# A change to a kernel

A Trainium2 kernel in raw Bass. Each change is traced through the code before it is run; then its result is given, and at the end why.

## The inputs

From the reference program:

~~~python
kernel_name = 'mk_macaron_d2_jaxref_r8_055f7f'
~~~

The reference program's inputs, by name, type and shape:

~~~text
L0_attn_x: float32 [4, 512, 128]
L0_attn_w_qkv: float32 [128, 384]
L0_attn_w_proj: float32 [128, 128]
L0_attn_b_proj: float32 [128]
L0_ffn_g1: float32 [128]
L0_ffn_Wq: float32 [128, 128]
L0_ffn_Wdkv: float32 [128, 64]
L0_ffn_Wuk: float32 [64, 128]
L0_ffn_Wuv: float32 [64, 128]
L0_ffn_Wo: float32 [128, 128]
L0_ffn_g2: float32 [128]
L0_ffn_gate_w: float32 [128, 8]
L0_ffn_w1: float32 [8, 128, 256]
L0_ffn_w2: float32 [8, 256, 128]
L1_attn_ln1_g: float32 [4, 128]
L1_attn_ln1_b: float32 [4, 128]
L1_attn_Wq: float32 [4, 128, 256]
L1_attn_bq: float32 [4, 256]
L1_attn_Wk: float32 [4, 128, 256]
L1_attn_bk: float32 [4, 256]
L1_attn_w_g: float32 [4, 256, 1]
L1_attn_Wp: float32 [4, 256, 256]
L1_attn_bp: float32 [4, 256]
L1_attn_Wf: float32 [4, 256, 128]
L1_attn_bf: float32 [4, 128]
L1_attn_ln2_g: float32 [4, 128]
L1_attn_ln2_b: float32 [4, 128]
L1_attn_W1: float32 [4, 128, 512]
L1_attn_b1: float32 [4, 512]
L1_attn_W2: float32 [4, 512, 128]
L1_attn_b2: float32 [4, 128]
L1_ffn_Wr: float32 [8, 128]
L1_ffn_Wqkv: float32 [8, 128, 384]
L1_ffn_Wo: float32 [8, 128, 128]
~~~

## The kernel

This version passes the check below. Parts that the changes do not touch are left out, as marked.

~~~python
from contextlib import ExitStack
import numpy as np
import concourse.bass as bass
from concourse import mybir
P = 128
B = 4
N = 512
D = 128
NT = N // P
TILES = B * NT
H = 16
HD = D // H
QUADS = H // 4
SLOT = 64
EXPERTS = 8
EXP_DIM = 256
DEPTH = 4
ADIM = 256
HID = 512
MEXP = 8
MK = 64
ROT = 64
NEG = -1.0e30
ALU = mybir.AluOpType
ACT = mybir.ActivationFunctionType
# ... lines 26 to 28 left out
AX = mybir.AxisListType
class Signal:
    def __init__(self, sem, per):
        self.sem, self.per = sem, per
    def __call__(self, b, k):
        return b * self.per + k
class Chain:
    def __init__(self, eng, sem, per):
        self.eng, self.sem, self.per, self.n, self.b = eng, sem, per, 0, 0
    def start(self, b):
        self.b, self.n = b, 0
    def __call__(self, ins):
        ins.then_inc(self.sem, 1)
        self.n += 1
    def wait(self):
        self.eng.wait_ge(self.sem, self.b * self.per + self.n)
    def wait_apart(self, go):
        self.wait()
        self.eng.sem_inc(go, 1)
    def end(self):
        assert self.n == self.per, (self.sem.name, self.n)
def take_semaphore(nc, ctx, name):
    handle = nc.alloc_semaphore(name)
    ctx.callback(lambda: nc.clear_and_free_semaphores([handle]))
    return handle
def end_module(nc):
    nc.all_engine_barrier()
class Kernel:
    pass
def open_buffers(nc, ctx, k):
    def sb(name, shape, dt=F32):
        return ctx.enter_context(nc.sbuf_tensor(name, shape, dt))
    k.x = sb("x", [P, TILES, D])
    k.y = sb("y", [P, TILES, D])
    k.ident = sb("ident", [P, P])
    k.identb = sb("identb", [P, P], BF16)
    k.mask_qk = sb("mask_qk", [P, P], BF16)
    k.mask_kq = sb("mask_kq", [P, P], BF16)
    k.half = sb("half", [P, TILES])
    k.w_mla = sb("w_mla", [P, 3 * D])
    k.w_mla_out = sb("w_mla_out", [P, D])
    k.w_att = sb("w_att", [P, 3 * D])
    k.w_att_out = sb("w_att_out", [P, D])
    k.b_att = sb("b_att", [P, D])
    k.bank = [ctx.enter_context(nc.psum_tensor(f"bank{i}", [P, 512], F32)) for i in range(8)]
def setup(nc, k, a):
    with ExitStack() as ctx:
        ctx.callback(end_module, nc)
        def sb(name, shape, dt=F32):
            return ctx.enter_context(nc.sbuf_tensor(name, shape, dt))
        def sem(name):
            return take_semaphore(nc, ctx, name)
        wdkv = sb("wdkv", [P, 64])
        wukv = sb("wukv", [64, 2 * D])
        wdkvT = sb("wdkvT", [64, P])
        g1 = sb("g1", [P, 1])
        loaded, weights, consts, ident_ok, step, ps, evac, done = (
            sem(n) for n in ("x_loaded", "weights_loaded", "consts_made", "ident_made", "setup_step",
                             "fold_ps", "fold_sb", "fold_done"))
        with nc.Block() as block:
            @block.sync
            def _(sp):
                sp.dma_start(wdkv[:, :], a["L0_ffn_Wdkv"]).then_inc(weights, 16)
                sp.dma_start(wukv[:, 0:D], a["L0_ffn_Wuk"]).then_inc(weights, 16)
                sp.dma_start(wukv[:, D:2 * D], a["L0_ffn_Wuv"]).then_inc(weights, 16)
                sp.dma_start(g1[:, :], a["L0_ffn_g1"].rearrange("(p o) -> p o", o=1)).then_inc(weights, 16)
                sp.dma_start(k.w_mla[:, 0:D], a["L0_ffn_Wq"]).then_inc(weights, 16)
                sp.dma_start(k.w_mla_out[:, :], a["L0_ffn_Wo"]).then_inc(weights, 16)
                sp.dma_start(k.w_att[:, :], a["L0_attn_w_qkv"]).then_inc(weights, 16)
                sp.dma_start(k.w_att_out[:, :], a["L0_attn_w_proj"]).then_inc(weights, 16)
                sp.dma_start(k.b_att[:, :], a["L0_attn_b_proj"].partition_broadcast(P)).then_inc(weights, 16)
                sp.wait_ge(loaded, 16)
                sp.wait_ge(weights, 16 * 9)
            @block.scalar
            def _(act):
                act.dma_start(k.x[:, :, :], a["L0_attn_x"].rearrange("b (t p) d -> p (b t) d", p=P)).then_inc(loaded, 16)
            @block.gpsimd
            def _(pool):
                pool.memset(k.ident[:, :], 0.0).then_inc(consts, 1)
                pool.memset(k.mask_qk[:, :], 0.0).then_inc(consts, 1)
                pool.memset(k.mask_kq[:, :], 0.0).then_inc(consts, 1)
                pool.memset(k.half[:, :], -0.5).then_inc(consts, 1)
                pool.wait_ge(consts, 4)
                pool.affine_select(out=k.ident[:, :], in_=k.ident[:, :], compare_op=ALU.not_equal, fill=1.0,
                                   base=0, pattern=[[-1, P]], channel_multiplier=1).then_inc(ident_ok, 1)
                pool.affine_select(out=k.mask_qk[:, :], in_=k.mask_qk[:, :], compare_op=ALU.is_ge, fill=NEG,
                                   base=0, pattern=[[-1, P]], channel_multiplier=1).then_inc(ident_ok, 1)
                pool.affine_select(out=k.mask_kq[:, :], in_=k.mask_kq[:, :], compare_op=ALU.is_ge, fill=NEG,
                                   base=0, pattern=[[1, P]], channel_multiplier=-1).then_inc(ident_ok, 1)
                pool.wait_ge(ident_ok, 3)
                pool.tensor_copy(k.identb[:, :], k.ident[:, :]).then_inc(consts, 1)
            @block.tensor
            def _(pe):
                pe.wait_ge(ident_ok, 3)
                pe.wait_ge(weights, 16 * 9)
                pe.transpose(k.bank[0][0:64, 0:P], wdkv[:, :], k.ident[:, :]).then_inc(ps, 1)
                pe.wait_ge(evac, 1)
                pe.matmul(k.bank[1][:, 0:2 * D], wdkvT[:, :], wukv[:, :], start=True, stop=True).then_inc(ps, 1)
            @block.vector
            def _(dve):
                dve.wait_ge(ps, 1)
                dve.tensor_copy(wdkvT[:, :], k.bank[0][0:64, 0:P]).then_inc(evac, 1)
                dve.wait_ge(weights, 16 * 9)
                dve.tensor_scalar(k.w_mla[:, 0:D], k.w_mla[:, 0:D], g1[:, 0:1], HD ** -0.5,
                                  ALU.mult, ALU.mult).then_inc(done, 1)
                dve.tensor_scalar(k.w_att[:, 0:D], k.w_att[:, 0:D], HD ** -0.5, None, ALU.mult).then_inc(done, 1)
                dve.wait_ge(ps, 2)
                dve.tensor_scalar(k.w_mla[:, D:3 * D], k.bank[1][:, 0:2 * D], g1[:, 0:1], None,
                                  ALU.mult).then_inc(done, 1)
def attention(nc, k, name, causal):
    with ExitStack() as ctx:
        ctx.callback(end_module, nc)
        def sb(n, shape, dt=F32):
            return ctx.enter_context(nc.sbuf_tensor(f"{name}_{n}", shape, dt))
        def sem(n):
            return take_semaphore(nc, ctx, f"{name}_{n}")
        def signal(n, per):
            return Signal(sem(n), per)
        w_in, w_out = (k.w_mla, k.w_mla_out) if causal else (k.w_att, k.w_att_out)
        eps = 1e-5
        stats = sb("stats", [P, TILES, 6])
        mv = sb("mv", [P, TILES, 2])
        half2 = sb("half2", [P, 2, TILES])
        var = sb("var", [P, 2, TILES])
        scale = sb("scale", [P, 2, TILES])
        h = sb("h", [P, NT, D])
        hT = sb("hT", [P, N])
        qk32 = sb("qk32", [P, NT, 2, D])
        v_new = sb("v_new", [P, NT, D])
        rest = sb("rest", [P, NT, 2, D])
        hi = sb("hi", [P, NT, 2, D], BF16)
        mid = sb("mid", [P, NT, 2, D], BF16)
        lo = sb("lo", [P, NT, 2, D], BF16)
        q_parts = sb("q_parts", [P, NT, H, SLOT], BF16)
        k_parts = sb("k_parts", [P, NT, H, SLOT], BF16)
        v_ones = sb("v_ones", [P, NT, H, 32])
        qT_max = sb("qT_max", [P, 2, N], BF16)
        qT = sb("qT", [P, 2, 2, N], BF16)
        kT = sb("kT", [P, 2, 4, N], BF16)
        negmax = sb("negmax", [P, H, NT])
        nm_rest = sb("nm_rest", [P, H, NT])
        nm_hi = sb("nm_hi", [P, H, NT], BF16)
        nm_mid = sb("nm_mid", [P, H, NT], BF16)
        probs = sb("probs", [P, 2, 4, NT * N])
        oT = sb("oT", [P, 2, N])
        rsum = sb("rsum", [P, 2, NT, 4])
        o = sb("o", [P, NT, D])
        oTn = sb("oTn", [P, N])
        bank = k.bank
        TQ = bank[0][:, 0:256].bitcast(BF16)
        TK = bank[0][:, 256:512].bitcast(BF16)
        S1 = [bank[1], bank[2]]
        AV = bank[3]
        S2 = [bank[4], bank[5], bank[6]]
        X = bank[7]
        XQ = bank[7][:, 0:256].bitcast(BF16)
        if causal:
            at = {0: 0, 1: 512, 3: 896, 2: 1024}
            rounds = [r for j in range(4) for r in ([(j, 0, 0)], [(j, 1, 0), (j, 3, 384)])]
            rounds[4:4] = [[(0, 2, 0), (1, 2, 256)]]
            rounds.append([(2, 2, 0), (3, 2, 256)])
        else:
            at = {kt: 512 * kt for kt in range(NT)}
            rounds = [[(j, kt, 0)] for j in range(4) for kt in range(NT)]
        R = len(rounds)
        assert QUADS * R % 3 == 1
        PAIRS = H // 2
        def q_from(kt):
            return P * kt if causal else 0
        def keys(t):
            return P * (t + 1) if causal else N
        s_go, s_init, s_var, s_scale = sem("pool_go"), sem("init"), sem("var_done"), sem("scale_done")
        s_aggr = sem("aggr_done")
        h_ready = signal("h_ready", 1)
        hT_ps = signal("hT_ps", 1)
        hT_sb = signal("hT_sb", 1)
        qkv_ps = signal("qkv_ps", NT)
        qk_sb = signal("qk_sb", NT)
        v_sb = signal("v_sb", NT)
        v_placed = signal("v_placed", 1)
        hi_sb = signal("hi_sb", 1)
        s_stats = sem("stats_done")
        rest_sb = signal("rest_sb", 2)
        parts_placed = signal("parts_placed", 1)
        mid_sb = signal("mid_sb", 1)
        turned_max = signal("turned_max", PAIRS)
        q_max_sb = signal("q_max_sb", PAIRS)
        k_sb = signal("k_sb", PAIRS)
        max_ps = signal("max_ps", PAIRS * 2 * NT)
        max_read = signal("max_read", PAIRS * 2 * NT)
        max_part = signal("max_part", 3 * PAIRS)
        max_rows = signal("max_rows", PAIRS)
        turned_q = signal("turned_q", PAIRS)
        q_sb = signal("q_sb", PAIRS)
        score_ps = signal("score_ps", QUADS * R)
        probs_sb = signal("probs_sb", QUADS * R)
        av_ps = signal("av_ps", QUADS)
        av_sb = signal("av_sb", QUADS)
        turned_o = signal("turned_o", QUADS)
        sum_inv = signal("sum_inv", QUADS)
        o_sb = signal("o_sb", QUADS)
        oT_ps = signal("oT_ps", 1)
        oT_sb = signal("oT_sb", 1)
        proj_ps = signal("proj_ps", 1)
        out_sb = signal("out_sb", 2)
        def fronts(d, g):
            a, b = 2 * g, 2 * g + 1
            return ([("turn_max", d, a)] + [("max", d, a, t) for t in range(NT)] +
                    [("turn_max", d, b), ("max_rows", d, a), ("max", d, b, 0), ("max", d, b, 1), ("turn_q", d, a),
                     ("max", d, b, 2), ("max", d, b, 3), ("max_rows", d, b)])
        def prep(d):
            return [("h", d)] + [("qkv", d, t) for t in range(NT)] + [("split", d)]
        def after(d, g):
            return [("av", d, g, kt) for kt in range(NT)] + [("o", d, g)]
        def merged(a, b):
            a, end = a[:-4], a[-4:]
            out, n = [], 0
            for i, step in enumerate(a):
                out.append(step)
                while n < len(b) and n * len(a) < (i + 1) * len(b):
                    out.append(b[n])
                    n += 1
            return out + b[n:] + end
        def beside(d, g, side):
            side = side[:LATE] + [("turn_q", d, 2 * g + 1)] + side[LATE:]
            out = []
            for r in range(R):
                out.append(("score", d, g, r))
                take = -(-len(side) // (R - r))
                out += side[:take]
                side = side[take:]
            return out
        LATE = 3
        quads = [beside(0, g, merged(fronts(0, g + 1), after(0, g - 1) if g else [])) for g in range(2)]
        tail = after(0, QUADS - 1) + [("turn_o", 0), ("proj", 0)]
        prologue = prep(0) + [("place", 0), ("place_v", 0)] + fronts(0, 0) + quads[0]
        steady = (quads[1] + beside(0, 2, merged(fronts(0, 3) + prep(1), after(0, 1))) +
                  beside(0, 3, after(0, 2)[:LATE] + [("place", 1)] + merged(fronts(1, 0), after(0, 2)[LATE:])) +
                  beside(1, 0, merged(fronts(1, 1), tail[:NT] + [("place_v", 1)] + tail[NT:])))
        epilogue = (quads[1] + beside(0, 2, merged(fronts(0, 3), after(0, 1))) +
                    beside(0, 3, after(0, 2)) + tail)
        phases = (("first", prologue), ("loop", steady), ("last", epilogue))
        in_x = ("h", "qkv", "turn_q", "o", "turn_o", "proj")
        assert [s for s in prologue if s[0] in in_x][-1] == ("turn_q", 0, 2)
        assert [s for s in steady if s[0] in in_x][-1] == ("turn_q", 1, 2)
        def run(eng, does):
            for phase, steps in phases:
                if phase == "loop":
                    with eng.Fori(0, B - 1) as b:
                        play(b, steps, does, prologue, 0)
                else:
                    play(0 if phase == "first" else B - 1, steps, does,
                         [] if phase == "first" else steady, 0 if phase == "first" else 1)
        def play(b, steps, does, before, shift):
            last = [(s[0], s[1] - shift) + s[2:] for s in before if s[0] in in_x][-1:]
            for s in steps:
                if s[0] in does:
                    does[s[0]](b + s[1], *s[2:], **({"x_was": (b, last[0] if last else None)}
                                                    if s[0] in in_x and does is PE_DOES else {}))
                if s[0] in in_x:
                    last = [s]
        PE_DOES = {}
        def wait_x_free(eng, x_was):
            b, s = x_was
            if s is None:
                return
            b = b + s[1]
            if s[0] == "h":
                eng.wait_ge(hT_sb.sem, hT_sb(b, 1))
            elif s[0] == "qkv":
                eng.wait_ge(v_sb.sem, v_sb(b, s[2] + 1))
            elif s[0] == "turn_q":
                eng.wait_ge(q_sb.sem, q_sb(b, s[2] + 1))
            elif s[0] == "o":
                eng.wait_ge(o_sb.sem, o_sb(b, s[2] + 1))
            elif s[0] == "turn_o":
                eng.wait_ge(oT_sb.sem, oT_sb(b, 1))
            elif s[0] == "proj":
                eng.wait_ge(out_sb.sem, out_sb(b, 1))
        with nc.Block() as block:
            @block.sync
            def _(sp):
                sp.nop()
            @block.gpsimd
            def _(pool):
                pool.memset(half2[:, :, :], -0.5).then_inc(s_init, 1)
                pool.wait_ge(s_init, 1)
                for i, tiles in enumerate((slice(0, NT), slice(NT, TILES))):
                    pool.wait_ge(s_var, i + 1)
                    pool.tensor_tensor(scale[:, :, tiles], var[:, :, tiles], half2[:, :, tiles],
                                       ALU.pow).then_inc(s_scale, 1)
                    if i == 0:
                        pool.memset(kT[:, :, :, :], 0.0).then_inc(s_init, 1)
                pool.memset(v_ones[:, :, :, :], 0.0).then_inc(s_init, 1)
                pool.wait_ge(s_init, 3)
                pool.memset(v_ones[:, :, :, HD:HD + 1], 1.0).then_inc(s_init, 1)
                def wait_apart(s, value):
                    pool.wait_ge(s.sem, value)
                    pool.sem_inc(s_go, 1)
                def place_v_step(b):
                    wait_apart(v_sb, v_sb(b, NT))
                    wait_apart(av_ps, av_ps(b, 0)) if not isinstance(b, int) or b > 0 else None
                    pool.tensor_copy(v_ones[:, :, :, 0:HD],
                                     v_new[:, :, :].rearrange("p t (h e) -> p t h e", e=HD)).then_inc(v_placed.sem, 1)
                def max_rows_step(b, p):
                    hs = slice(2 * p, 2 * p + 2)
                    def rows(i):
                        return q_parts[:, :, hs, 48 + i].rearrange("p t h -> p h t")
                    wait_apart(max_read, max_read(b, 8 * (p + 1)))
                    pool.tensor_copy(nm_hi[:, hs, :], negmax[:, hs, :]).then_inc(max_part.sem, 1)
                    pool.wait_ge(max_part.sem, max_part(b, 3 * p + 1))
                    pool.tensor_tensor(nm_rest[:, hs, :], negmax[:, hs, :], nm_hi[:, hs, :],
                                       ALU.subtract).then_inc(max_part.sem, 1)
                    pool.tensor_copy(rows(0), nm_hi[:, hs, :])
                    wait_apart(max_part, max_part(b, 3 * p + 2))
                    pool.tensor_copy(nm_mid[:, hs, :], nm_rest[:, hs, :]).then_inc(max_part.sem, 1)
                    pool.wait_ge(max_part.sem, max_part(b, 3 * p + 3))
                    pool.tensor_tensor(rows(2), nm_rest[:, hs, :], nm_mid[:, hs, :], ALU.subtract)
                    pool.tensor_copy(rows(1), nm_mid[:, hs, :]).then_inc(max_rows.sem, 1)
                run(pool, { "place_v": place_v_step, "max_rows": max_rows_step})
            @block.scalar
            def _(act):
                def h_step(b):
                    act.wait_ge(hT_ps.sem, hT_ps(b, 1))
                    act.copy(hT[:, :], X[:, :]).then_inc(hT_sb.sem, 1)
                def qkv_step(b, t):
                    act.wait_ge(qkv_ps.sem, qkv_ps(b, t + 1))
                    act.copy(qk32[:, t, :, :].rearrange("p s d -> p (s d)"), X[:, 0:2 * D]).then_inc(qk_sb.sem, 1)
                    act.copy(v_new[:, t, :], X[:, 2 * D:3 * D]).then_inc(v_sb.sem, 1)
                def turn_max_step(b, p):
                    g, i = p // 2, 2 * (p % 2)
                    act.wait_ge(turned_max.sem, turned_max(b, p + 1))
                    if isinstance(b, int) and b == 0 and p == 0:
                        act.wait_ge(s_init, 2)
                    if not (isinstance(b, int) and b == 0 and g < 2):
                        act.wait_ge(score_ps.sem, score_ps(b, R * (g - 1)))
                        act.wait_ge(max_ps.sem, max_ps(b, 8 * (p - 1)))
                    act.copy(qT_max[:, p % 2, :], TQ[:, :]).then_inc(q_max_sb.sem, 1)
                    act.copy(kT[0:64, g % 2, i, :], TK[0:64, :])
                    act.copy(kT[64:128, g % 2, i + 1, :], TK[64:128, :]).then_inc(k_sb.sem, 1)
                def score_step(b, g, r):
                    n = R * g + r
                    act.wait_ge(score_ps.sem, score_ps(b, n + 1))
                    if r == 0 and not (isinstance(b, int) and b == 0 and g < 2):
                        act.wait_ge(av_ps.sem, av_ps(b, g - 1))
                    j, kt = rounds[r][0][:2]
                    if causal and kt == 2:
                        dst = probs[:, g % 2, j:j + 2, at[2]:at[2] + 256]
                        src = S2[n % 3][:, :].rearrange("p (j q) -> p j q", j=2)
                    else:
                        dst = probs[:, g % 2, j, at[kt]:at[kt] + N]
                        src = S2[n % 3][:, :]
                    act.activation(dst, src, ACT.Exp).then_inc(probs_sb.sem, 1)
                def av_step(b, g, kt):
                    if kt < NT - 1:
                        return
                    act.wait_ge(av_ps.sem, av_ps(b, g + 1))
                    act.copy(oT[:, g % 2, :], AV[:, :]).then_inc(av_sb.sem, 1)
                def turn_o_step(b):
                    act.wait_ge(oT_ps.sem, oT_ps(b, 1))
                    act.copy(oTn[:, :], X[:, :]).then_inc(oT_sb.sem, 1)
                run(act, {"h": h_step, "qkv": qkv_step, "turn_max": turn_max_step, "score": score_step,
                          "av": av_step, "turn_o": turn_o_step})
            @block.vector
            def _(dve):
                def variances(i, tiles):
                    for t in tiles:
                        ins = dve.bn_stats(stats[:, t, :], k.x[:, t, :])
                    ins.then_inc(s_stats, 1)
                    dve.wait_ge(s_stats, i + 1)
                    for t in tiles:
                        ins = dve.bn_aggr(mv[:, t, :], stats[:, t, :])
                    ins.then_inc(s_aggr, 1)
                    dve.wait_ge(s_aggr, i + 1)
                    own = slice(tiles[0], tiles[-1] + 1)
                    dve.tensor_scalar(var[:, 0, own], mv[:, own, 1], eps, None, ALU.add)
                    dve.tensor_scalar(var[:, 1, own], mv[:, own, 1], 1.0 + 1e-6 if causal else 1.0,
                                      1e-6 * eps if causal else eps, ALU.mult, ALU.add).then_inc(s_var, 1)
                variances(0, range(NT))
                dve.memset(q_parts[:, :, :, 51:SLOT], 0.0)
                dve.memset(k_parts[:, :, :, 51:SLOT], 0.0)
                dve.memset(k_parts[:, :, :, 48:51], 1.0)
                def h_step(b):
                    first = isinstance(b, int) and b == 0
                    dve.wait_ge(s_scale, 1 if first else 2)
                    for t in range(NT):
                        tok = k.x[:, b * NT + t, :]
                        if causal:
                            dve.tensor_scalar(k.y[:, b * NT + t, :], tok, mv[:, b * NT + t, 0:1],
                                              scale[:, 0, bass.ds(b * NT + t, 1)], ALU.subtract, ALU.mult)
                        ins = dve.tensor_scalar(h[:, t, :], tok, mv[:, b * NT + t, 0:1],
                                                scale[:, 1, bass.ds(b * NT + t, 1)], ALU.subtract, ALU.mult)
                    ins.then_inc(h_ready.sem, 1)
                    if first:
                        variances(1, range(NT, TILES))
                def split_step(b):
                    dve.wait_ge(qk_sb.sem, qk_sb(b, NT))
                    dve.tensor_copy(hi[:, :, :, :], qk32[:, :, :, :]).then_inc(hi_sb.sem, 1)
                    dve.wait_ge(hi_sb.sem, hi_sb(b, 1))
                    dve.tensor_tensor(rest[:, :, :, :], qk32[:, :, :, :], hi[:, :, :, :],
                                      ALU.subtract).then_inc(rest_sb.sem, 1)
                    dve.wait_ge(rest_sb.sem, rest_sb(b, 1))
                    dve.tensor_copy(mid[:, :, :, :], rest[:, :, :, :]).then_inc(mid_sb.sem, 1)
                    dve.wait_ge(mid_sb.sem, mid_sb(b, 1))
                    dve.tensor_tensor(lo[:, :, :, :], rest[:, :, :, :], mid[:, :, :, :],
                                      ALU.subtract).then_inc(rest_sb.sem, 1)
                def place_step(b):
                    dve.wait_ge(rest_sb.sem, rest_sb(b, 2))
                    dve.memset(q_parts[:, :, :, 48:51], 0.0)
                    for dst, i, slots in ((q_parts, 0, (hi, hi, hi, mid, mid, lo)), (k_parts, 1, (hi, mid, lo, hi, mid, hi))):
                        for s, part in enumerate(slots):
                            ins = dve.tensor_copy(dst[:, :, :, 8 * s:8 * s + 8],
                                                  part[:, :, i, :].rearrange("p t (h e) -> p t h e", e=HD))
                    ins.then_inc(parts_placed.sem, 1)
                def max_step(b, p, t):
                    for j in range(2):
                        n = 8 * p + 2 * t + j
                        dve.wait_ge(max_ps.sem, max_ps(b, n + 1))
                        dve.tensor_reduce(negmax[:, 2 * p + j, t:t + 1], S1[j][:, 0:keys(t)], AX.X, ALU.max,
                                          negate=True).then_inc(max_read.sem, 1)
                def turn_q_step(b, p):
                    dve.wait_ge(turned_q.sem, turned_q(b, p + 1))
                    if not (isinstance(b, int) and b == 0 and p < 4):
                        dve.wait_ge(score_ps.sem, score_ps(b, R * (p // 2 - 1)))
                    dve.tensor_copy(qT[:, (p // 2) % 2, p % 2, :], XQ[:, :]).then_inc(q_sb.sem, 1)
                def o_step(b, g):
                    dve.wait_ge(turned_o.sem, turned_o(b, g + 1))
                    Xo = X[:, :].rearrange("p (t j e) -> p t j e", t=NT, j=4)
                    dve.reciprocal(rsum[:, g % 2, :, :], Xo[:, :, :, HD]).then_inc(sum_inv.sem, 1)
                    dve.wait_ge(sum_inv.sem, sum_inv(b, g + 1))
                    oo = o[:, :, :].rearrange("p t (g j e) -> p t g j e", g=QUADS, j=4)
                    dve.tensor_tensor(oo[:, :, g, :, :], Xo[:, :, :, 0:HD],
                                      rsum[:, g % 2, :, :].unsqueeze(3).to_broadcast([P, NT, 4, HD]),
                                      ALU.mult).then_inc(o_sb.sem, 1)
                def proj_step(b):
                    dve.wait_ge(proj_ps.sem, proj_ps(b, 1))
                    dst = k.y if causal else k.x
                    tok = dst[:, bass.ds(b * NT, NT), :]
                    dve.tensor_tensor(tok, X[:, :].rearrange("p (t d) -> p t d", t=NT), tok,
                                      ALU.add).then_inc(out_sb.sem, 1)
                    dve.wait_ge(out_sb.sem, out_sb(b, 1))
                    if causal:
                        dve.sem_inc(out_sb.sem, 1)
                    else:
                        dve.tensor_tensor(tok, k.b_att[:, :].unsqueeze(1).to_broadcast([P, NT, D]), tok,
                                          ALU.add).then_inc(out_sb.sem, 1)
                run(dve, {"h": h_step, "split": split_step, "place": place_step, "max": max_step, "turn_q": turn_q_step,
                          "o": o_step, "proj": proj_step})
            @block.tensor
            def _(pe):
                def h_step(b, x_was):
                    pe.wait_ge(h_ready.sem, h_ready(b, 1))
                    wait_x_free(pe, x_was)
                    for t in range(NT):
                        ins = pe.transpose(X[:, P * t:P * t + P], h[:, t, :], k.ident[:, :])
                    ins.then_inc(hT_ps.sem, 1)
                def qkv_step(b, t, x_was):
                    wait_x_free(pe, x_was)
                    if t == 0:
                        pe.wait_ge(hT_sb.sem, hT_sb(b, 1))
                    pe.matmul(X[:, 0:3 * D], hT[:, P * t:P * t + P], w_in[:, :],
                              start=True, stop=True).then_inc(qkv_ps.sem, 1)
                def turn(dst, parts, p):
                    for t in range(NT):
                        ins = pe.transpose(dst[:, P * t:P * t + P],
                                           parts[:, t, 2 * p:2 * p + 2, :].rearrange("p h s -> p (h s)"),
                                           k.identb[:, :])
                    return ins
                def turn_max_step(b, p):
                    if p == 0:
                        pe.wait_ge(parts_placed.sem, parts_placed(b, 1))
                    if not (isinstance(b, int) and b == 0 and p == 0):
                        pe.wait_ge(k_sb.sem, k_sb(b, p))
                    turn(TQ, q_parts, p)
                    turn(TK, k_parts, p).then_inc(turned_max.sem, 1)
# ... lines 504 to 517 left out
                def turn_q_step(b, p, x_was):
                    pe.wait_ge(max_rows.sem, max_rows(b, p + 1))
                    wait_x_free(pe, x_was)
                    turn(XQ, q_parts, p).then_inc(turned_q.sem, 1)
# ... lines 522 to 551 left out
                def o_step(b, g, x_was):
                    pe.wait_ge(av_sb.sem, av_sb(b, g + 1))
                    wait_x_free(pe, x_was)
                    for t in range(NT):
                        ins = pe.transpose(X[:, P * t:P * t + P], oT[:, g % 2, P * t:P * t + P], k.ident[:, :])
                    ins.then_inc(turned_o.sem, 1)
                def turn_o_step(b, x_was):
                    pe.wait_ge(o_sb.sem, o_sb(b, QUADS))
                    wait_x_free(pe, x_was)
                    for t in range(NT):
                        ins = pe.transpose(X[:, P * t:P * t + P], o[:, t, :], k.ident[:, :])
                    ins.then_inc(oT_ps.sem, 1)
                def proj_step(b, x_was):
                    pe.wait_ge(oT_sb.sem, oT_sb(b, 1))
                    wait_x_free(pe, x_was)
                    for t in range(NT):
                        ins = pe.matmul(X[:, P * t:P * t + P], oTn[:, P * t:P * t + P], w_out[:, :],
                                        start=True, stop=True)
                    ins.then_inc(proj_ps.sem, 1)
                PE_DOES.update({"h": h_step, "qkv": qkv_step, "turn_max": turn_max_step, "max": max_step,
                                "turn_q": turn_q_step, "score": score_step, "av": av_step, "o": o_step,
                                "turn_o": turn_o_step, "proj": proj_step})
                run(pe, PE_DOES)
def experts(nc, k, a, name):
    with ExitStack() as ctx:
        ctx.callback(end_module, nc)
        def sb(n, shape, dt=F32):
            return ctx.enter_context(nc.sbuf_tensor(f"{name}_{n}", shape, dt))
        def sem(n):
            return take_semaphore(nc, ctx, f"{name}_{n}")
        def signal(n, per):
            return Signal(sem(n), per)
        CH = EXP_DIM // P
        FAR = -3.0e38
        TAKEN = 3.0e38
# ... lines 587 to 606 left out
        T, G = bank[0], bank[1]
# ... lines 608 to 618 left out
        with nc.Block() as block:
            @block.sync
            def _(sp):
                sp.dma_start(gate_w[:, :], a["L0_ffn_gate_w"]).then_inc(s_w, 16)
                sp.dma_start(g2[:, :], a["L0_ffn_g2"].rearrange("(p o) -> p o", o=1)).then_inc(s_w, 16)
                sp.dma_start(w1[:, :, :], a["L0_ffn_w1"].rearrange("e d h -> d e h")).then_inc(s_w, 16)
                sp.dma_start(w2[:, :, :, :], a["L0_ffn_w2"].rearrange("e (c p) d -> p e c d", p=P)).then_inc(s_w, 16)
                sp.wait_ge(s_w, 64)
            @block.gpsimd
            def _(pool):
                pool.memset(drop[:, :, :], FAR).then_inc(s_init, 1)
                pool.memset(logits[:, :, :], FAR).then_inc(s_init, 1)
                pool.wait_ge(s_sq, 2)
                pool.tensor_scalar(rms[:, :], ms[:, :], 1.0 / D, 1e-6, ALU.mult, ALU.add).then_inc(s_ms, 1)
                pool.wait_ge(s_ms, 1)
                pool.tensor_tensor(ms[:, :], rms[:, :], k.half[:, :], ALU.pow).then_inc(s_rms, 1)
# ... lines 635 to 640 left out
                def copy_h(b):
                    act.wait_ge(hT_ps.sem, hT_ps(b, 1))
                    act.mul(hT[:, :], T[:, :], g2[:, 0:1]).then_inc(hT_sb.sem, 1)
# ... lines 644 to 661 left out
            def _(dve):
# ... lines 663 to 670 left out
                def scale_h(b):
                    for t in range(NT):
                        ins = dve.tensor_scalar(h[:, t, :], k.y[:, b * NT + t, :], ms[:, bass.ds(b * NT + t, 1)],
                                                None, ALU.mult)
                    ins.then_inc(h_ready.sem, 1)
                def batch(b, more):
# ... lines 677 to 682 left out
                    for t in range(NT):
                        ins = dve.max(best[:, t, :], logits[:, t, 0:EXPERTS])
                    own(ins)
                    own.wait()
# ... lines 687 to 709 left out
                    for e in range(EXPERTS):
# ... lines 711 to 713 left out
                        O = bank[2 + e % 2]
# ... lines 715 to 731 left out
            def _(pe):
                pe.wait_ge(s_w, 64)
                def turn_h(b):
                    pe.wait_ge(h_ready.sem, h_ready(b, 1))
                    for t in range(NT):
                        ins = pe.transpose(T[:, P * t:P * t + P], h[:, t, :], k.ident[:, :])
                    ins.then_inc(hT_ps.sem, 1)
                def batch(b, more):
# ... lines 740 to 744 left out
                    def up(e):
                        if e >= 2:
                            pe.wait_ge(hid_sb.sem, hid_sb(b, e - 1))
                        for c in range(CH):
                            ins = pe.matmul(bank[4 + 2 * (e % 2) + c][:, :], w1[:, e, P * c:P * c + P], hT[:, :],
                                            start=True, stop=True)
                        ins.then_inc(hid_ps.sem, 1)
                    def down(e):
                        pe.wait_ge(hid_sb.sem, hid_sb(b, e + 1))
                        if not isinstance(b, int) or b > 0 or e >= 2:
                            pe.wait_ge(s_weighed, b * EXPERTS + max(e - 1, 0))
                        for t in range(NT):
                            for c in range(CH):
                                ins = pe.matmul(bank[2 + e % 2][:, P * t:P * t + P], hidden[:, e % 2, c, P * t:P * t + P],
                                                w2[:, e, c, :], start=c == 0, stop=c == CH - 1)
                        ins.then_inc(out_ps.sem, 1)
# ... lines 761 to 771 left out
def rope_table():
    half = ROT // 2
    inv = (np.float32(1.0) / np.power(np.float32(10000.0), np.arange(half, dtype=np.float32)
                                      * np.float32(2.0) / np.float32(ROT))).astype(np.float32)
    ang = (np.arange(N, dtype=np.float32)[:, None] * inv).astype(np.float32)
    c, s = np.cos(ang).astype(np.float32), np.sin(ang).astype(np.float32)
    return np.ascontiguousarray(np.concatenate([c, c, s, s], axis=1))
def mosa(nc, k, a, name):
    with ExitStack() as ctx:
        ctx.callback(end_module, nc)
        def sb(n, shape, dt=F32):
            return ctx.enter_context(nc.sbuf_tensor(f"{name}_{n}", shape, dt))
        def sem(n):
            return take_semaphore(nc, ctx, f"{name}_{n}")
        def signal(n, per):
            return Signal(sem(n), per)
        E = MEXP
        PAIRS = E // 2
        TAKEN = -1.0
# ... lines 791 to 860 left out
        with nc.Block() as block:
            @block.sync
            def _(sp):
                sp.dma_start(router_rows[:, :], a["L1_ffn_Wr"]).then_inc(s_wr, 16)
                sp.dma_start(w_qkv[:, :, :], a["L1_ffn_Wqkv"].rearrange("e d j -> d e j")).then_inc(s_w, 16)
                sp.dma_start(w_out[:, :, :], a["L1_ffn_Wo"].rearrange("e d j -> d e j")).then_inc(s_w, 16)
                sp.dma_start(rope[:, :, :], a["rope"].rearrange("(t p) j -> p t j", p=P)).then_inc(s_w, 16)
                sp.wait_ge(s_wr, 16)
                sp.wait_ge(s_w, 48)
# ... lines 870 to 872 left out
                def step(ins):
                    nonlocal n
                    ins.then_inc(s_ms, 1)
                    n += 1
                    pool.wait_ge(s_ms, n)
# ... lines 878 to 915 left out
                def copy_h(b):
                    act.copy(h[:, :, :], k.y[:, bass.ds(b * NT, NT), :]).then_inc(copied.sem, 1)
                def chosen_tokens(b):
                    act.wait_ge(xg_ps.sem, xg_ps(b, 1))
                    act.copy(xg[:, :], bank[0][:, :]).then_inc(xg_sb.sem, 1)
                def chosen_turns(b):
                    act.wait_ge(tab_ps.sem, tab_ps(b, 1))
                    act.copy(turn[:, :], bank[1][:, :]).then_inc(tab_sb.sem, 1)
                def gate_copy(b, i):
                    act.wait_ge(bc_ps.sem, bc_ps(b, i + 1))
                    act.copy(gate_sb[:, i, :], bank[2 + i % 2][:, :]).then_inc(g_sb.sem, 1)
# ... lines 927 to 957 left out
            def _(dve):
# ... lines 959 to 983 left out
                for r in range(MK // 8):
                    src = gate[:, :] if r == 0 else work[:, (r - 1) % 2, :]
                    first(dve.max(best[:, :], src))
                    first.wait()
                    first(dve.match_replace(out=work[:, r % 2, :], in_to_replace=best[:, :], in_values=src,
# ... lines 989 to 1013 left out
                def make_onehot(b):
                    for c in range(NT):
                        ins = dve.tensor_tensor(onehot[:, c, :].rearrange("p (e j) -> p e j", e=E),
                                                rankT[:, c, bass.ds(b * 32, E)].unsqueeze(2).to_broadcast([P, E, MK]),
                                                count[:, :, :], ALU.is_equal)
                    ins.then_inc(hot.sem, 1)
                def make_scatter(b, i):
                    dve.wait_ge(g_sb.sem, g_sb(b, i + 1))
                    dve.scalar_tensor_tensor(out=scatter[:, i, :], in0=bank[4 + i % 2][:, :], scalar=slot[:, 0:1],
                                             in1=gate_sb[:, i, :], op0=ALU.is_equal, op1=ALU.mult).then_inc(sc_sb.sem, 1)
                def batch(b, more):
# ... lines 1025 to 1041 left out
                    own.wait()
                    own(dve.tensor_reduce(top[:, :], scores[:, :, :], AX.X, ALU.max))
                    own.wait()
                    dve.tensor_tensor(scores[:, :, :], scores[:, :, :], top[:, :].unsqueeze(2).to_broadcast([P, PAIRS, MK]),
# ... lines 1046 to 1100 left out
                def gather_tokens(b, chunks):
                    if 0 in chunks:
                        pe.wait_ge(copied.sem, copied(b, 1))
                        pe.wait_ge(hot.sem, hot(b, 1))
                    for c in chunks:
                        ins = pe.matmul(bank[0][:, :], h[:, c, :], onehot[:, c, :], start=c == 0, stop=c == NT - 1)
                    if c == NT - 1:
                        ins.then_inc(xg_ps.sem, 1)
                def gather_turns(b, chunks):
                    for c in chunks:
                        ins = pe.matmul(bank[1][:, :], rope[:, c, :], onehot[:, c, :], start=c == 0, stop=c == NT - 1)
                    if c == NT - 1:
                        ins.then_inc(tab_ps.sem, 1)
                def spread(b, i):
                    if i >= 2:
                        pe.wait_ge(sc_sb.sem, sc_sb(b, i - 1))
                    sel = select[:, b * PAIRS + i, :]
                    pe.matmul(bank[4 + i % 2][:, :], sel, rank[:, :], start=True, stop=True)
                    for part in range(3):
                        ins = pe.matmul(bank[2 + i % 2][:, :], sel, gate_part[:, part, :], start=part == 0, stop=part == 2)
                    ins.then_inc(bc_ps.sem, 1)
# ... lines 1122 to 1183 left out
def additive(nc, k, a, name="add"):
    with ExitStack() as ctx:
        ctx.callback(end_module, nc)
        def sb(n, shape, dt=F32):
            return ctx.enter_context(nc.sbuf_tensor(f"{name}_{n}", shape, dt))
        def sem(n):
            return take_semaphore(nc, ctx, f"{name}_{n}")
        def signal(n, per):
            return Signal(sem(n), per)
        C2 = ADIM // P
        CH = HID // P
        TOKEN_SCALE = 16 ** -0.5
        W = D + 1
# ... lines 1197 to 1242 left out
        G = sb("G", [P, C2, B])
        bkG = sb("bkG", [P, C2, B])
        wG = sb("wG", [P, C2, B, D])
        M = sb("M", [P, B, D])
# ... lines 1247 to 1270 left out
        def cols(x, n):
            return x.rearrange("o (c p) -> p (o c)", p=P)
        with nc.Block() as block:
# ... lines 1274 to 1314 left out
                    def rsqrt_var(j):
                        pool.wait_ge(ln_step.sem, ln_step(i, j + 1))
                        pool.tensor_tensor(rstd[:, :], var[:, :], k.half[:, :], ALU.pow).then_inc(ln_done.sem, 1)
# ... lines 1318 to 1372 left out
            def _(dve):
# ... lines 1374 to 1390 left out
                with dve.Fori(0, DEPTH) as i:
# ... lines 1392 to 1447 left out
                    dve.wait_ge(q_sq.sem, q_sq(i, TILES))
                    dve.tensor_scalar(ss[:, :, :], ss[:, :, :], 1e-24, None, ALU.max).then_inc(ss_ok.sem, 1)
                    dve.wait_ge(inv_ok.sem, inv_ok(i, 1))
                    dve.wait_ge(f_sb.sem, f_sb(i, TILES))
# ... lines 1452 to 1459 left out
                    own.wait()
                    dve.tensor_scalar(over[:, 0, :], over[:, 0, :], 1e-24, None, ALU.max).then_inc(over_ok.sem, 1)
                    own(dve.tensor_scalar(u[:, :], bank[0][:, 64:64 + B], ln[:, 0:1], None, ALU.mult))
                    own.wait()
# ... lines 1464 to 1553 left out
                    def turn(j):
                        for b in range(B):
                            n = B * j + b
                            pe.wait_ge(zn_ok.sem, zn_ok(i, n + 1))
                            if b >= 2:
                                pe.wait_ge(hT_sb.sem, hT_sb(i, n - 1))
                            for t in range(NT):
                                ins = pe.transpose(bank[b % 2][:, P * t:P * t + P], zn[:, NT * b + t, :], k.ident[:, :])
                            ins.then_inc(hT_ps.sem, 1)
# ... lines 1563 to 1614 left out
                    def up(b):
                        pe.wait_ge(hT_sb.sem, hT_sb(i, B + b + 1))
                        for c in range(CH):
                            if b > 0:
                                pe.wait_ge(hid_sb.sem, hid_sb(i, CH * (b - 1) + c + 1))
                            pe.matmul(bank[4 + c][:, :], w1[:, P * c:P * c + P], hT[:, b, :], start=True,
                                      stop=True).then_inc(hid_ps.sem, 1)
                    def down(b):
                        pe.wait_ge(hid_sb.sem, hid_sb(i, CH * (b + 1)))
                        if b >= 2:
                            pe.wait_ge(out_read.sem, out_read(i, b - 1))
                        for t in range(NT):
                            for c in range(CH):
                                ins = pe.matmul(bank[2 + b % 2][:, P * t:P * t + P], hidden[:, b % 2, c, P * t:P * t + P],
                                                w2[:, c, :], start=c == 0, stop=c == CH - 1)
                        ins.then_inc(out_ps.sem, 1)
# ... lines 1631 to 1635 left out
def whole(nc, k, a):
    attention(nc, k, "mla1", True)
    experts(nc, k, a, "moe1")
    attention(nc, k, "att", False)
    attention(nc, k, "mla2", True)
    experts(nc, k, a, "moe2")
    mosa(nc, k, a, "mosa1")
    additive(nc, k, a)
    mosa(nc, k, a, "mosa2")
def macaron_kernel(nc, out, **a):
    with ExitStack() as ctx:
        k = Kernel()
        open_buffers(nc, ctx, k)
        setup(nc, k, a)
        whole(nc, k, a)
        stored = ctx.enter_context(nc.semaphore("stored"))
        with nc.Block() as block:
            @block.sync
            def _(sp):
                sp.dma_start(out.rearrange("b (t p) d -> p (b t) d", p=P), k.x[:, :, :]).then_inc(stored, 16)
                sp.wait_ge(stored, 16)
_INS = ["L0_attn_x", "L0_attn_w_qkv", "L0_attn_w_proj", "L0_attn_b_proj", "L0_ffn_g1", "L0_ffn_Wq", "L0_ffn_Wdkv",
# ... lines 1658 to 1661 left out
def kernel(**inputs):
# ... lines 1663 to 1666 left out
    for name in _INS + ["rope"]:
        arr = np.ascontiguousarray(rope_table() if name == "rope" else inputs[name])
        arrays[f"in_{name}"] = arr
        args[name] = nc.dram_tensor(f"in_{name}", arr.shape, mybir.dt.from_np(arr.dtype), kind="ExternalInput").ap()
    out = nc.dram_tensor("out_0", (B, N, D), F32, kind="ExternalOutput").ap()
# ... lines 1672 to 1675 left out
~~~

## The check

Each version is built for the chip and then run in the instruction-level simulator with its race detector on. The run must end, and the outputs must be finite and agree with the reference within bounds. A version can fail by a data race, a semaphore race, a deadlock, NaN or inf, wrong values, a read of memory that it has not written, or a refusal by the build. The simulator fills memory that was never written with NaN and refuses most reads of bytes that still belong to an earlier tile.

## Change 1, to the kernel above

~~~diff
--- before.py
+++ after.py
@@ -233,9 +233,8 @@
         out_sb = signal("out_sb", 2)
         def fronts(d, g):
             a, b = 2 * g, 2 * g + 1
-            return ([("turn_max", d, a)] + [("max", d, a, t) for t in range(NT)] +
-                    [("turn_max", d, b), ("max_rows", d, a), ("max", d, b, 0), ("max", d, b, 1), ("turn_q", d, a),
-                     ("max", d, b, 2), ("max", d, b, 3), ("max_rows", d, b)])
+            return [("turn_max", d, a), ("max", d, a, 0), ("max", d, a, 1), ("turn_max", d, b), ("max", d, a, 2),
+                    ("max", d, a, 3), ("max_rows", d, a), ("max", d, b, 0), ("max", d, b, 1), ("max", d, b, 2), ("turn_q", d, a), ("max", d, b, 3), ("max_rows", d, b)]
         def prep(d):
             return [("h", d)] + [("qkv", d, t) for t in range(NT)] + [("split", d)]
         def after(d, g):
@@ -258,11 +257,11 @@
                 out += side[:take]
                 side = side[take:]
             return out
-        LATE = 3
+        LATE = 4
         quads = [beside(0, g, merged(fronts(0, g + 1), after(0, g - 1) if g else [])) for g in range(2)]
         tail = after(0, QUADS - 1) + [("turn_o", 0), ("proj", 0)]
         prologue = prep(0) + [("place", 0), ("place_v", 0)] + fronts(0, 0) + quads[0]
-        steady = (quads[1] + beside(0, 2, merged(fronts(0, 3) + prep(1), after(0, 1))) +
+        steady = (quads[1] + beside(0, 2, merged(merged(fronts(0, 3), prep(1)[:4]) + prep(1)[4:], after(0, 1))) +
                   beside(0, 3, after(0, 2)[:LATE] + [("place", 1)] + merged(fronts(1, 0), after(0, 2)[LATE:])) +
                   beside(1, 0, merged(fronts(1, 1), tail[:NT] + [("place_v", 1)] + tail[NT:])))
         epilogue = (quads[1] + beside(0, 2, merged(fronts(0, 3), after(0, 1))) +
~~~

### Trace

1. The diff, in order.
   - `fronts`: `("turn_max", d, b)` moves ahead of `("max", d, a, 2)`, and `("turn_q", d, a)` moves behind `("max", d, b, 2)`. This touches bank 0, `qT_max`, `kT`, `S1`, `X`, `turned_max`, `k_sb` and `turned_q`.
   - `LATE`: 3 becomes 4. It places `turn_q` of pair 2g+1, and in quad 3 the split of `after(0, 2)` around `("place", 1)`.
   - `steady`, quad 2: h and qkv 0..2 of the next batch are merged into `fronts(0, 3)`; qkv 3 and split follow. This touches `X`, `h`, `hT`, `qk32` and `v_new`.

2. Build asserts. New `fronts` still has 13 steps; `merged` holds back `max b2, turn_q a, max b3, max_rows b`. The prologue's last X user is `turn_q` 2, because pair 1's turn sits at index 4. Steady's last is `("turn_q", 1, 2)`, because all of `tail` precedes the held-back four. R = 10 or 16, and 40 % 3 and 64 % 3 are both 1. All three asserts hold.

3. Does the earlier `turn_max` of pair b overwrite bank 0 in use? PE does `pe.wait_ge(k_sb.sem, k_sb(b, p))`. For p = 1 that is one increment, placed after ACT's TQ copy and its two TK copies. The Trainium skill gives ScalarE a strict FIFO queue. Bank 0 is free by then.

4. Does ACT overwrite operands of the still pending max a2 and a3? Pair 1 writes `qT_max[:, 1, :]` and `kT` heads 2 and 3; pair 0 lives in slot 0 and heads 0 and 1. For p = 2 of batch 0 the explicit wait is skipped, but `turned_max` 3 follows all pair 0 matmuls on PE, and matmuls complete in program order. For p = 3, pair 1's eight precede it. For p = 5, `max_ps(b, 32)` covers pair 3 and `score_ps(b, R)` covers quad 0's use of the `kT` slot. In steady, p = 0 of batch b+1 waits for max count 56 and scores through quad 2 of batch b. All are earlier list entries.

5. The max order remains a0..a3, b0..b3, so `n = 8 * p + 2 * t + j` still matches. `max_rows` a precedes `turn_q` a, at indices 6 and 10. Pool writes `q_parts` of pair a's heads; `turn_max` b reads other heads. The PE `max_step` body is left out.

6. Is `turn_q` 2g+1 late for the scores needing heads 2 and 3? The first causal round with j = 2 is r = 5. The shortest side is the epilogue's quad 3: five `after` steps plus the turn, six. Takes are 1 at r0, r1, r2, r3 and r4, so index 4 comes out after score 4 and before score 5. Non-causal: after score 4, needed at 8. Quad 0 has 14 entries and takes 2, 2, 2, giving the turn after r2. The margin is zero rounds in one place, yet the order is right. The PE `score_step` wait is left out.

7. Steady, quad 3: `after(0, 2)[:4]` gives av 0..3, then turn_q 7, then `place` 1. DVE's `turn_q_step` waits `turned_q(b, 8)` before `place_step` rewrites `q_parts`, so the last read is over. Merged with `[o 2]`, the o step comes directly after `turn_max(1, 0)`; its `av_sb(b, 3)` comes from an av 3 earlier in ACT's list. PE's `parts_placed` wait is met by DVE, which needs only its own split and earlier turns.

8. Quad 2 merge. Inner: h after entry 0, then qkv 0, 1, 2 spread over nine steps, then `max b2, turn_q 6, max b3, max_rows 7, qkv 3, split`. Outer: av 0..3 and o 1 enter after i = 0, 3, 6, 9, 12; the last four are held back. X handovers: turn_q 6 behind qkv 2 or o 1 uses `v_sb(b, 3)` (next batch) or `o_sb`; qkv 3 behind turn_q 6 waits `q_sb(b, 7)`. `play` computes `last` from this same list, so each PE write waits for the actual previous reader. `v_sb` follows the qk copy on ACT, covering both reads.

9. Early reuse of `v_new`, `hT`, `h`? h(1) stays after all of quad 1, whose av steps consume batch b's values. `hT` is rewritten by ACT after its own `qkv_ps` waits. `h` is rewritten after DVE has waited on much later PE work. `qk32` of batch b was split long before, and DVE's `h_ready` for the next batch orders that ahead of the new copies. The PE av wait on `v_placed` is left out, but the distance to it is not shortened past quad 1. Split still follows qkv 3, so `qk_sb(b, 4)` is an earlier entry.

10. A deadlock from this reordering needs a wait on a later list entry. Counts for turn_q, max, av and qkv stay monotone, and every printed wait names an earlier entry or the same step's partner. In steady's last quad, `place_v` follows the four av steps it waits on. No cycle appears.

11. Weighing: no printed line fails. The riskiest point is turn_q 7 in the causal epilogue, emitted between scores 4 and 5; `rounds[4:4]` puts the (0, 2), (1, 2) round fifth, which closes it. The forecast is a pass, with residual doubt in the unseen PE score and max waits.

Verdict before the run: it passes the check (chance of passing: 88 in 100).

### Result

The version passed the check.

## Why change 1 passed

A near version deadlocked:

~~~text
DeadlockException: Deadlock detected!
simulate(): machine quiescent with 64 timeline(s) still parked — deadlock:
  core 0 I-163: parked on SemWait { wait: SyncWait { sync_type: semaphore, id: 121, ant_name: Some("mla1_max_read"), wait_mode: sem_ge_imm, wait_value: Some(8), wait_reg: None }, receive_overhead_ns: 8 }
  core 0 I-1688: parked on SemWait { wait: SyncWait { sync_type: semaphore, id: 121, ant_name: Some("mla1_max_read"), wait_mode: sem_ge_imm, wait_value: Some(5), wait_reg: None }, receive_overhead_ns: 29 }
[cut]
~~~

From that version to this one:

~~~diff
--- before.py
+++ after.py
@@ -234,5 +234,6 @@
         def fronts(d, g):
             a, b = 2 * g, 2 * g + 1
-            return [("turn_max", d, a)] + [("max", d, a, t) for t in (3,2,1,0)] + [("turn_max", d, b), ("max_rows", d, a), ("max", d, b, 0), ("max", d, b, 1), ("turn_q", d, a), ("max", d, b, 2), ("max", d, b, 3), ("max_rows", d, b)]
+            return [("turn_max", d, a), ("max", d, a, 0), ("max", d, a, 1), ("turn_max", d, b), ("max", d, a, 2),
+                    ("max", d, a, 3), ("max_rows", d, a), ("max", d, b, 0), ("max", d, b, 1), ("max", d, b, 2), ("turn_q", d, a), ("max", d, b, 3), ("max_rows", d, b)]
         def prep(d):
             return [("h", d)] + [("qkv", d, t) for t in range(NT)] + [("split", d)]
@@ -257,5 +258,5 @@
                 side = side[take:]
             return out
-        LATE = 3
+        LATE = 4
         quads = [beside(0, g, merged(fronts(0, g + 1), after(0, g - 1) if g else [])) for g in range(2)]
         tail = after(0, QUADS - 1) + [("turn_o", 0), ("proj", 0)]
~~~

The rule comes from the code: the `max` handshakes count by token tile, not by position in the list. DVE uses `n = 8 * p + 2 * t + j` and waits `max_ps(b, n + 1)` before adding one to `max_read`, so within a pair the tiles must be emitted with t rising.

The near version emitted `for t in (3,2,1,0)`. For p = 0, t = 3, j = 0 this gives n = 6, so DVE needs `max_ps` at 7 when nothing has been produced. The message shows `mla1_max_read` awaited at 5 by I-1688. That is likely PE guarding the reuse of an `S1` bank for n = 6 (n - 1 = 5), but its lines are left out. No read can then occur. I-163, waiting for 8, is likely Pool's `max_read(b, 8 * (p + 1))` in `max_rows_step`, a follower.

This version splits the tiles around `("turn_max", d, b)` yet keeps a0, a1, a2, a3, then b0 to b3. DVE therefore waits for 1 to 8 in pair 0 and 9 to 16 in pair 1, each matching production order.

The moved `turn_max` of pair b is held by `pe.wait_ge(k_sb.sem, k_sb(b, p))`. It writes the other `qT_max` slot and kT heads 2 and 3, leaving the operands of a2 and a3 alone.

On a chip. No chip run of this version is shown, and a pass in the simulator leaves that open.

The trace in hindsight. The forecast was right. Step 5 decided it: the tile order still matches `n = 8 * p + 2 * t + j`, the property whose loss stopped the near version. Step 11 ranked turn_q 7 as riskiest instead; its placement between scores 4 and 5 recounts correctly.

Step 9 is false where, asked about `v_new`, it rests on quad 1 "whose av steps consume batch b's values". The printed reader of `v_new` is Pool's `place_v_step`, which copies it into `v_ones`.

Steps 5, 6 and 9 rested partly on left-out PE bodies of max, score and av. The pass settles those doubts for the simulator only.

To carry over. When step lists shared by several engines are reordered, check each semaphore target computed from a step's index: for this `max` handshake, the indices within a pair must stay rising, while other steps may be placed between them if they wait, directly or through another engine, for no later list entry.
